# Splitting the first tile's u evacuation and hi/lo split into halves, with the surrounding start-up order on the scalar, vector and tensor engines

A Trainium2 kernel in raw Bass, reviewed for correctness before it was run.

## The reference

~~~python
import numpy as np
import jax
import jax.numpy as jnp
def _softmax(x, axis=-1):
    return jax.nn.softmax(x, axis=axis)
def _gelu(x):
    return jax.nn.gelu(x, approximate=True)
def _silu(x):
    return jax.nn.silu(x)
def _sigmoid(x):
    return jax.nn.sigmoid(x)
def _layernorm(x, axis=-1, eps=1e-05):
    m = jnp.mean(x, axis=axis, keepdims=True)
    v = jnp.var(x, axis=axis, keepdims=True)
    return (x - m) / jnp.sqrt(v + eps)
def _scatter_add(tgt, idx, src, axis=0):
    return tgt.at[idx].add(src)
def _segment_sum(src, seg, n):
    return jax.ops.segment_sum(src, seg, n)
kernel_name = 'mk_cond_resid_d2_seqx_r8_4d8286'
def setup_inputs(seed: int=0):
    np.random.seed(seed)
    _w = jnp.asarray
    def _rec_inputs():
        import jax
        import jax.numpy as jnp
        _rk = jax.random.key(seed)
        x = -0.000125 + 0.9999 * jax.random.normal(jax.random.fold_in(_rk, 1), (64, 32, 512), jnp.float32)
        _lenS = 32 - jax.random.randint(jax.random.fold_in(_rk, 7), (64,), 0, max(1, 32 // 4) + 1, jnp.int32)
        _lenS2 = 32 - jax.random.randint(jax.random.fold_in(_rk, 8), (64,), 0, max(1, 32 // 4) + 1, jnp.int32)
        itok_B_3_7 = jax.random.randint(jax.random.fold_in(_rk, 11), (64,), 3, 8, jnp.int32)
        itok_B_0_15 = jax.random.randint(jax.random.fold_in(_rk, 12), (64,), 0, 16, jnp.int32)
        return (x, itok_B_3_7, itok_B_0_15)
    x, itok_B_3_7, itok_B_0_15 = _rec_inputs()
    def _L0_cond_setup():
        import jax, jax.numpy as jnp
        import numpy as np
        MAX_LORAS, OUT, IN = (8, 512, 512)
        B, S = (4, 256)
        key = jax.random.key(seed)
        k1, k2, k3 = jax.random.split(key, 3)
        x = jax.random.normal(k1, (B, S, IN), dtype=jnp.float32)
        weight = jax.random.normal(k2, (MAX_LORAS, OUT, IN), dtype=jnp.float32) * 0.02
        adapter_ids = jax.random.randint(k3, (B,), 0, MAX_LORAS, dtype=jnp.int32)
        return {'x': x, 'weight': weight, 'adapter_ids': adapter_ids}
    _L0_cond_all = _L0_cond_setup()
    _L0_cond_in = {k: v for k, v in _L0_cond_all.items() if k in ('weight',)}
    del _L0_cond_all
    def _L1_cond_setup():
        import jax, jax.numpy as jnp
        import numpy as np
        B, C, T = (64, 32, 512)
        S, D = (16, 32)
        key = jax.random.key(seed)
        k1, k2, k3 = jax.random.split(key, 3)
        x = jax.random.normal(k1, (B, C, T), dtype=jnp.float32)
        condition = jax.random.randint(k2, (B,), 0, S, dtype=jnp.int64)
        bound = float(np.sqrt(6.0 / C))
        weights = jax.random.uniform(k3, (S, C, D), dtype=jnp.float32, minval=-bound, maxval=bound)
        return {'x': x, 'condition': condition, 'weights': weights}
    _L1_cond_all = _L1_cond_setup()
    _L1_cond_in = {k: v for k, v in _L1_cond_all.items() if k in ('weights',)}
    del _L1_cond_all
    return {'x': x, 'itok_B_3_7': itok_B_3_7, 'itok_B_0_15': itok_B_0_15, 'L0_cond_weight': _L0_cond_in['weight'], 'L1_cond_weights': _L1_cond_in['weights']}
def reference(x, itok_B_3_7, itok_B_0_15, L0_cond_weight, L1_cond_weights):
    import jax
    import jax.numpy as jnp
    def _L0_cond_ref(x, weight, adapter_ids):
        import jax, jax.numpy as jnp
        import numpy as np
        MAX_LORAS, OUT, IN = (8, 512, 512)
        B, S = (4, 256)
        w = weight[adapter_ids]
        return jnp.einsum('bsi,boi->bso', x, w)
    def _L1_cond_ref(x, condition, weights):
        import jax, jax.numpy as jnp
        import numpy as np
        B, C, T = (64, 32, 512)
        S, D = (16, 32)
        W = weights[condition]
        return jnp.einsum('bct,bcd->bdt', x, W)
    x = x + _L0_cond_ref(x, L0_cond_weight, itok_B_3_7)
    x = x + _L1_cond_ref(x, itok_B_0_15, L1_cond_weights)
    return x
_drawn_inputs = setup_inputs
def setup_inputs(seed=0):
    import zlib
    import numpy as np
    out = dict(_drawn_inputs(seed))
    spreads = {}
    factors = {}
    for name, (base, spread) in spreads.items():
        noise = np.random.default_rng([zlib.crc32(name.encode()), seed]).standard_normal(out[name].shape)
        drawn = base * np.exp(spread * noise) if base else spread * noise
        out[name] = jnp.asarray(drawn.astype(out[name].dtype))
    for name, factor in factors.items():
        out[name] = (out[name] * factor).astype(out[name].dtype)
    return out
~~~

## The kernel before

This version passed the check below.

~~~python
from contextlib import ExitStack
import concourse.bass as bass
import numpy as np
from concourse import mybir
F32 = mybir.dt.float32
BF16 = mybir.dt.bfloat16
F32R = mybir.dt.float32r
I32 = mybir.dt.int32
U32 = mybir.dt.uint32
ALU = mybir.AluOpType
AX = mybir.AxisListType
P = 128
BATCH, CH, STEPS = 64, 32, 512
ADAPTERS, CONDS = 8, 16
ROWS = BATCH * CH
SLOTS = P // CH
CHUNKS = STEPS // P
MIN_TILES = BATCH // SLOTS
MAX_TILES = (BATCH + ADAPTERS * (SLOTS - 1)) // SLOTS
GROUP = 4
WARM_UP = 16
LOOPS = (MIN_TILES - GROUP) // GROUP
C_SLOT = 0
C_BEFORE = C_SLOT + MAX_TILES * SLOTS
C_XROW = C_BEFORE + BATCH
C_WROW = C_XROW + 1
C_IDENT = C_WROW + 1
C_MASK = C_IDENT + P
C_BLOCK = C_MASK + SLOTS
C_END = C_BLOCK + CH
I_ADAPTER, I_COND, I_ALL = C_IDENT, C_IDENT + 1, C_IDENT + 2
HEAD = I_ALL + BATCH
M_USED = 0
M_N_USED = M_USED + ADAPTERS
M_N_TILES = M_N_USED + 1
M_PLACE = M_N_TILES + 1
M_NEW = M_PLACE + MAX_TILES
M_END = M_NEW + MAX_TILES
def constants():
    c = np.zeros((P, C_END), np.float32)
    row = np.arange(P)
    c[:, C_SLOT:C_BEFORE] = np.arange(MAX_TILES * SLOTS)
    c[:, C_BEFORE:C_XROW] = np.arange(BATCH) < row[:, None]
    c[:, C_XROW] = ROWS + row % CH
    c[:, C_WROW] = row % CH
    c[:, C_IDENT:C_MASK] = np.eye(P)
    c[:, C_MASK:C_BLOCK] = row[:, None] // CH == np.arange(SLOTS)
    c[:, C_BLOCK:C_END] = row[:, None] % CH == np.arange(CH)
    return c
def build(nc, x, head, w0, w1, const, out):
    with ExitStack() as ctx:
        def sb(name, shape, dt=F32):
            return ctx.enter_context(nc.sbuf_tensor(name, shape, dt))
        def sem(name):
            return ctx.enter_context(nc.semaphore(name))
        w_raw = sb("w_raw", [P, GROUP, CHUNKS * STEPS])
        w_hi = sb("w_hi", [P, ADAPTERS, CHUNKS * STEPS], F32R)
        w_lo = sb("w_lo", [P, ADAPTERS, CHUNKS * STEPS], F32R)
        x_tile = sb("x_tile", [P, GROUP, STEPS])
        w1_rows = sb("w1_rows", [P, GROUP, CH])
        w1_eye = sb("w1_eye", [P, 2, CH])
        block = sb("block", [P, 2, P])
        u_hi = sb("u_hi", [P, 2, CHUNKS * P], F32R)
        u_lo = sb("u_lo", [P, 2, CHUNKS * P], F32R)
        z_tile = sb("z_tile", [P, 2, STEPS])
        head_sb = sb("head_sb", [P, HEAD], I32)
        const_sb = sb("const_sb", [P, C_END - C_IDENT])
        ones = sb("ones", [BATCH, P], BF16)
        zeros = sb("zeros", [P, STEPS], BF16)
        ones_row = sb("ones_row", [P, ADAPTERS])
        onehot = sb("onehot", [BATCH, ADAPTERS], BF16)
        below = sb("below", [BATCH, ADAPTERS])
        same_before = sb("same_before", [BATCH, BATCH])
        rank = sb("rank", [BATCH, 1])
        batch_at = sb("batch_at", [BATCH, SLOTS, P], BF16)
        cond_at = sb("cond_at", [BATCH, SLOTS, P], BF16)
        tiles = sb("tiles", [P, ADAPTERS], I32)
        tiles_end = sb("tiles_end", [1, ADAPTERS])
        present = sb("present", [1, ADAPTERS])
        places_end = sb("places_end", [1, ADAPTERS])
        named = sb("named", [1, ADAPTERS])
        at_place = sb("at_place", [1, ADAPTERS, ADAPTERS])
        base_terms = sb("base_terms", [BATCH, ADAPTERS])
        base = sb("base", [BATCH, 1])
        in_slot = sb("in_slot", [BATCH, MAX_TILES * SLOTS], BF16)
        x_index = sb("x_index", [P, MAX_TILES], U32)
        w1_index = sb("w1_index", [P, MAX_TILES], U32)
        last_tile = sb("last_tile", [1, 1])
        act_dummy = sb("act_dummy", [1, 1])
        tile_no = sb("tile_no", [1, MAX_TILES])
        ended = sb("ended", [1, MAX_TILES, ADAPTERS])
        later_place = sb("later_place", [1, MAX_TILES])
        meta = sb("meta", [1, M_END], I32)
        counts_ps = ctx.enter_context(nc.psum_tensor("counts_ps", [P, ADAPTERS], F32))
        batch_ps = ctx.enter_context(nc.psum_tensor("batch_ps", [P, MAX_TILES], F32))
        cond_ps = ctx.enter_context(nc.psum_tensor("cond_ps", [P, MAX_TILES], F32))
        u_ps = [ctx.enter_context(nc.psum_tensor(f"u_ps{i}", [P, CHUNKS * P], F32)) for i in range(2)]
        z_ps = [ctx.enter_context(nc.psum_tensor(f"z_ps{i}", [P, STEPS], F32)) for i in range(2)]
        head_landed = sem("head_landed")
        rest_landed = sem("rest_landed")
        chunk_landed = [sem(f"chunk_landed{i}") for i in range(CHUNKS)]
        weight_landed = [sem(f"weight_landed{i}") for i in range(ADAPTERS)]
        weights_in = sem("weights_in")
        x_landed = [sem(f"x_landed{i}") for i in range(GROUP)]
        w1_landed = [sem(f"w1_landed{i}") for i in range(GROUP)]
        rows_asked = sem("rows_asked")
        rows_zeroed = sem("rows_zeroed")
        table_step = sem("table_step")
        zeros_set = sem("zeros_set")
        onehot_ready = sem("onehot_ready")
        counts_ready = sem("counts_ready")
        in_slot_ready = sem("in_slot_ready")
        batch_ready = sem("batch_ready")
        cond_ready = sem("cond_ready")
        zeroed = sem("zeroed")
        cond_zeroed = sem("cond_zeroed")
        batch_at_ready = sem("batch_at_ready")
        cond_at_ready = sem("cond_at_ready")
        used_ready = sem("used_ready")
        index_ready = sem("index_ready")
        meta_ready = sem("meta_ready")
        eye_added = sem("eye_added")
        w_hi_ready = sem("w_hi_ready")
        w_split = sem("w_split")
        w1_eye_ready = sem("w1_eye_ready")
        block_ready = sem("block_ready")
        u_ready = sem("u_ready")
        u_hi_ready = sem("u_hi_ready")
        u_split = sem("u_split")
        z_ready = sem("z_ready")
        z_copied = sem("z_copied")
        z_stored = [sem(f"z_stored{i}") for i in range(2)]
        def const_of(start, width, rows=P):
            if start < C_IDENT:
                return head_sb[0:rows, start:start + width].bitcast(F32)
            return const_sb[0:rows, start - C_IDENT:start - C_IDENT + width]
        def id_of(start, width=1):
            return head_sb[0:BATCH, start:start + width]
        def entry(eng, at, largest, least=0):
            return eng.value_load(meta[0:1, at:at + 1] if isinstance(at, int) else meta[0:1, bass.ds(at, 1)],
                                  min_val=least, max_val=largest)
        def chunk_of(parts, k, c):
            at = slice(c * STEPS, (c + 1) * STEPS)
            return parts[:, k, at] if isinstance(k, int) else parts[:, bass.ds(k, 1), at].squeeze(1)
        def chunk_count(k, c):
            return k * CHUNKS + (c + 1)
        def first_for(eng, g, r):
            return entry(eng, M_NEW + GROUP * g + r, ADAPTERS - 1)
        def slot_rows(at):
            rows = at[:].rearrange("b j (i c) -> b (j i) c", c=CH)
            return rows[:, 0:SLOTS * SLOTS:SLOTS + 1, :]
        def known(g, r, least):
            return not isinstance(g, int) or GROUP * g + r >= least
        def pair_uses(g, r):
            return 2 * g + r // 2
        prog = ctx.enter_context(nc.Block())
        @prog.sync
        def _(sp):
            sp.dma_start(head_sb[:], head).then_inc(head_landed, 16)
            sp.dma_start(const_sb[:], const).then_inc(rest_landed, 16)
            sp.wait_ge(used_ready, 1)
            which = entry(sp, M_USED, ADAPTERS - 1)
            for c in range(CHUNKS):
                sp.dma_start(chunk_of(w_raw, 0, c),
                             w0[bass.ds(which, 1), :, c * STEPS:(c + 1) * STEPS].rearrange("a p n -> p (a n)")
                             ).then_inc(chunk_landed[c], 16)
            sp.wait_ge(meta_ready, 1)
            n_used = entry(sp, M_N_USED, ADAPTERS, 1)
            def pass_on(k):
                sp.wait_ge(weight_landed[k], 32)
                sp.sem_inc(weights_in, 1)
            def load_from(k):
                with sp.If(n_used > k):
                    if k >= GROUP:
                        sp.wait_ge(w_split, chunk_count(k - GROUP, CHUNKS - 1))
                    which = entry(sp, M_USED + k, ADAPTERS - 1)
                    for h in range(2):
                        if k == 1 or h == 0:
                            sp.wait_ge(rows_asked, 2 + h if k == 1 else k + 2)
                        half = slice(h * CHUNKS // 2 * STEPS, (h + 1) * CHUNKS // 2 * STEPS)
                        sp.dma_start(w_raw[:, k % GROUP, half],
                                     w0[bass.ds(which, 1), :, half].rearrange("a p n -> p (a n)")
                                     ).then_inc(weight_landed[k], 16)
                    if k > 1:
                        pass_on(k - 1)
                    if k + 1 < ADAPTERS:
                        load_from(k + 1)
                    else:
                        pass_on(k)
                if k > 1:
                    with sp.Else():
                        pass_on(k - 1)
            load_from(1)
        @prog.gpsimd
        def _(pool):
            nc.gpsimd.memset(batch_at[:], 0.0).then_inc(zeroed, 1)
            nc.gpsimd.memset(ones[:], 1.0)
            pool.wait_ge(zeroed, 1)
            nc.gpsimd.iota(slot_rows(batch_at), pattern=[[0, SLOTS], [0, CH]], base=-BATCH,
                           channel_multiplier=1,
                           allow_small_or_imprecise_dtypes=True).then_inc(batch_at_ready, 1)
            nc.gpsimd.memset(x_tile[:], 0.0).then_inc(rows_zeroed, 1)
            pool.wait_ge(rows_zeroed, 1)
            def gather_x(t):
                if t >= GROUP:
                    pool.wait_ge(u_ready, t - GROUP + 1)
                nc.gpsimd.indirect_dma_start(
                    x_tile[:, t % GROUP, :], None, x,
                    bass.IndirectOffsetOnAxis(ap=x_index[:, t:t + 1], axis=0),
                    bounds_check=ROWS - 1, oob_is_err=False,
                    engine_sem=rows_asked).then_inc(x_landed[t % GROUP], 16)
            def gather_w1(t):
                if t >= GROUP:
                    pool.wait_ge(w1_eye_ready, t - GROUP + 1)
                nc.gpsimd.indirect_dma_start(
                    w1_rows[:, t % GROUP, :], None, w1,
                    bass.IndirectOffsetOnAxis(ap=w1_index[:, t:t + 1], axis=0),
                    bounds_check=CONDS * CH - 1, oob_is_err=False).then_inc(w1_landed[t % GROUP], 16)
            def scatter(t):
                pool.wait_ge(z_copied, t + 1)
                nc.gpsimd.indirect_dma_start(
                    out, bass.IndirectOffsetOnAxis(ap=x_index[:, t:t + 1], axis=0),
                    z_tile[:, t % 2, :], None,
                    bounds_check=ROWS - 1, oob_is_err=False).then_inc(z_stored[t % 2], 16)
            def step(t):
                gather_w1(t + GROUP)
                gather_x(t + GROUP)
                if t >= 1:
                    scatter(t - 1)
            def from_tile(t):
                def finish():
                    for last in range(t - 1, t + GROUP):
                        scatter(last)
                    for parity in range(2):
                        pool.wait_ge(z_stored[parity], 16 * ((t + GROUP + 1 - parity) // 2))
                if t + GROUP == MAX_TILES:
                    finish()
                    return
                with pool.If(n_tiles > t + GROUP):
                    step(t)
                    from_tile(t + 1)
                with pool.Else():
                    finish()
            pool.wait_ge(index_ready, 1)
            gather_w1(0)
            pool.wait_ge(index_ready, 2)
            gather_x(0)
            for t in range(1, GROUP):
                gather_w1(t)
                gather_x(t)
            for t in range(MIN_TILES - GROUP):
                step(t)
            pool.wait_ge(meta_ready, 1)
            n_tiles = entry(pool, M_N_TILES, MAX_TILES, MIN_TILES)
            from_tile(MIN_TILES - GROUP)
        @prog.scalar
        def _(act):
            act.wait_ge(zeros_set, 1)
            nc.scalar.copy(act_dummy[:], zeros[0:1, 0:1])
            act.wait_ge(cond_zeroed, 1)
            act.wait_ge(head_landed, 16)
            nc.scalar.copy(slot_rows(cond_at),
                           id_of(I_COND).unsqueeze(2).broadcast_to([BATCH, SLOTS, CH])).then_inc(cond_at_ready, 1)
            def chunk_hi(k, c):
                nc.scalar.copy(chunk_of(w_hi, k, c), chunk_of(w_raw, k % GROUP, c)).then_inc(w_hi_ready, 1)
            def hi_of(k):
                with act.If(k > 0):
                    act.wait_ge(eye_added, k + CHUNKS)
                    for c in range(CHUNKS):
                        chunk_hi(k, c)
            def u_high(g, r):
                act.wait_ge(u_ready, GROUP * g + r + 1)
                nc.scalar.copy(u_hi[:, r % 2, :], u_ps[r % 2][:]).then_inc(u_hi_ready, 1)
            def z_out(g, r):
                act.wait_ge(z_ready, GROUP * g + r + 1)
                if known(g, r, 2):
                    act.wait_ge(z_stored[r % 2], 16 * pair_uses(g, r))
                nc.scalar.copy(z_tile[:, r % 2, :], z_ps[r % 2][:]).then_inc(z_copied, 1)
            def step(g, r, k=None):
                more = not isinstance(g, int) or r + 2 < MAX_TILES
                if more and k is None:
                    k = first_for(act, g, r + 2)
                if known(g, r, 1):
                    z_out(g, r - 1)
                u_high(g, r + 1)
                if more:
                    hi_of(k)
            def from_tile(t):
                def finish():
                    z_out(0, t - 1)
                    z_out(0, t)
                if t + 1 == MAX_TILES:
                    finish()
                    return
                with act.If(n_tiles > t + 1):
                    step(0, t)
                    from_tile(t + 1)
                with act.Else():
                    finish()
            act.wait_ge(meta_ready, 1)
            n_tiles = entry(act, M_N_TILES, MAX_TILES, MIN_TILES)
            k1, k2 = first_for(act, 0, 1), first_for(act, 0, 2)
            for c in range(CHUNKS):
                if c == CHUNKS - 1:
                    u_high(0, 0)
                act.wait_ge(eye_added, c + 1)
                chunk_hi(0, c)
            hi_of(k1)
            step(0, 0, k2)
            for r in range(1, GROUP):
                step(0, r)
            with act.Fori(1, LOOPS) as g:
                for r in range(GROUP):
                    step(g, r)
            for t in range(GROUP * LOOPS, MIN_TILES - 1):
                step(0, t)
            from_tile(MIN_TILES - 1)
        @prog.vector
        def _(dve):
            marked = [0]
            def mark(ins):
                marked[0] += 1
                ins.then_inc(table_step, 1)
                return marked[0]
            def after(step):
                dve.wait_ge(table_step, step)
            v = nc.vector
            v.memset(zeros[:], 0.0).then_inc(zeros_set, 1)
            v.memset(cond_at[:], 0.0).then_inc(cond_zeroed, 1)
            ones_set = mark(v.memset(ones_row[:], 1.0))
            dve.wait_ge(head_landed, 16)
            adapter_no = const_of(C_SLOT, ADAPTERS, BATCH)
            v.tensor_scalar(onehot[:], adapter_no, id_of(I_ADAPTER), None, ALU.is_equal).then_inc(onehot_ready, 1)
            mark(v.tensor_scalar(below[:], adapter_no, id_of(I_ADAPTER), None, ALU.is_lt))
            ranked = mark(v.scalar_tensor_tensor(same_before[:], id_of(I_ALL, BATCH), id_of(I_ADAPTER),
                                                 const_of(C_BEFORE, BATCH, BATCH), ALU.is_equal, ALU.mult,
                                                 accum_out=rank[:]))
            dve.wait_ge(counts_ready, 1)
            tiled = mark(v.tensor_scalar(tiles[:], counts_ps[:], 1.0 / SLOTS, 0.5 - 0.5 / SLOTS,
                                         ALU.mult, ALU.add))
            seen = mark(v.tensor_scalar(present[:], counts_ps[0:1, :], 0.0, None, ALU.is_gt))
            after(tiled)
            based = mark(v.scalar_tensor_tensor(base_terms[:], tiles[0:BATCH, :], float(SLOTS), below[:],
                                                ALU.mult, ALU.mult, accum_out=base[:]))
            after(seen)
            placed = mark(v.tensor_tensor_scan(places_end[:], ones_row[0:1, :], present[:], 0.0,
                                               ALU.mult, ALU.add))
            after(based)
            v.tensor_scalar(in_slot[:], const_of(C_SLOT, MAX_TILES * SLOTS, BATCH), rank[:], base[:],
                            ALU.subtract, ALU.is_equal).then_inc(in_slot_ready, 1)
            naming = mark(v.tensor_tensor(named[:], present[:], const_of(C_SLOT, ADAPTERS, 1), ALU.mult))
            sq = [1, ADAPTERS, ADAPTERS]
            after(placed)
            matched = mark(v.tensor_tensor(at_place[:],
                                           const_of(C_SLOT + 1, ADAPTERS, 1).unsqueeze(2).broadcast_to(sq),
                                           places_end[:].unsqueeze(1).broadcast_to(sq), ALU.is_equal))
            tiled_to = mark(v.tensor_tensor_scan(tiles_end[:], ones_row[0:1, :], tiles[0:1, :], 0.0,
                                                 ALU.mult, ALU.add))
            after(matched)
            matched = mark(v.tensor_tensor(at_place[:], at_place[:],
                                           named[:].unsqueeze(1).broadcast_to(sq), ALU.mult))
            dve.wait_ge(cond_ready, 1)
            v.tensor_scalar(w1_index[:], cond_ps[:], float(CH), const_of(C_WROW, 1), ALU.mult,
                            ALU.add).then_inc(index_ready, 1)
            dve.wait_ge(batch_ready, 1)
            v.tensor_scalar(x_index[:], batch_ps[:], float(CH), const_of(C_XROW, 1), ALU.mult,
                            ALU.add).then_inc(index_ready, 1)
            after(matched)
            with nc.allow_low_precision(reason="small whole numbers"):
                v.tensor_reduce(meta[:, M_USED:M_USED + ADAPTERS], at_place[:], AX.X,
                                ALU.add).then_inc(used_ready, 1)
            after(tiled_to)
            lasting = mark(v.tensor_scalar(last_tile[:], tiles_end[:, ADAPTERS - 1:ADAPTERS], -1.0, None,
                                           ALU.add))
            mark(v.tensor_copy(meta[:, M_N_TILES:M_N_TILES + 1], tiles_end[:, ADAPTERS - 1:ADAPTERS]))
            mark(v.tensor_copy(meta[:, M_N_USED:M_N_USED + 1], places_end[:, ADAPTERS - 1:ADAPTERS]))
            after(lasting)
            after(mark(v.tensor_scalar(tile_no[:], const_of(C_SLOT, MAX_TILES, 1), last_tile[:], None, ALU.min)))
            wide = [1, MAX_TILES, ADAPTERS]
            after(mark(v.tensor_tensor(ended[:], tiles_end[:].unsqueeze(1).broadcast_to(wide),
                                       tile_no[:].unsqueeze(2).broadcast_to(wide), ALU.is_le)))
            after(mark(v.tensor_tensor(ended[:], ended[:], present[:].unsqueeze(1).broadcast_to(wide),
                                       ALU.mult)))
            with nc.allow_low_precision(reason="small whole numbers"):
                counted = mark(v.tensor_reduce(meta[:, M_PLACE:M_PLACE + MAX_TILES], ended[:], AX.X, ALU.add))
            after(counted)
            place, new = (slice(m + 1, m + MAX_TILES) for m in (M_PLACE, M_NEW))
            after(mark(v.tensor_tensor(later_place[:, 1:], meta[:, place],
                                       meta[:, M_PLACE:M_PLACE + MAX_TILES - 1], ALU.is_gt)))
            v.tensor_tensor(meta[:, new], meta[:, place], later_place[:, 1:], ALU.mult).then_inc(meta_ready, 1)
            def add_eye(k, chunks=range(CHUNKS)):
                whole = w_raw[:, k, :] if isinstance(k, int) else w_raw[:, bass.ds(k % GROUP, 1), :].squeeze(1)
                blocks = whole.rearrange("p (m c) -> p m c", c=P)
                diag = blocks[:, chunks.start * (CHUNKS + 1):(chunks.stop - 1) * (CHUNKS + 1) + 1:CHUNKS + 1, :]
                v.tensor_tensor(diag, diag, const_of(C_IDENT, P).unsqueeze(1).broadcast_to([P, len(chunks), P]),
                                ALU.add).then_inc(eye_added, 1)
            def chunk_lo(k, c):
                dve.wait_ge(w_hi_ready, chunk_count(k, c))
                v.tensor_tensor(chunk_of(w_lo, k, c), chunk_of(w_raw, k % GROUP, c),
                                chunk_of(w_hi, k, c).bitcast(F32), ALU.subtract).then_inc(w_split, 1)
            def eye_of(k):
                with dve.If(k > 0):
                    dve.wait_ge(weights_in, k)
                    add_eye(k)
            def lo_of(k):
                with dve.If(k > 0):
                    for c in range(CHUNKS):
                        chunk_lo(k, c)
            def diagonal(g, r):
                t, buf = GROUP * g + r, r % GROUP
                dve.wait_ge(w1_landed[buf], 16 * (g + r // GROUP + 1))
                v.tensor_tensor(w1_eye[:, r % 2, :], w1_rows[:, buf, :], const_of(C_BLOCK, CH),
                                ALU.add).then_inc(w1_eye_ready, 1)
                dve.wait_ge(w1_eye_ready, t + 1)
                if known(g, r, 2):
                    dve.wait_ge(u_ready, t - 1)
                shape = [P, SLOTS, CH]
                v.tensor_tensor(block[:, r % 2, :].rearrange("p (j d) -> p j d", d=CH),
                                w1_eye[:, r % 2, :].unsqueeze(1).broadcast_to(shape),
                                const_of(C_MASK, SLOTS).unsqueeze(2).broadcast_to(shape),
                                ALU.mult).then_inc(block_ready, 1)
            def u_low(g, r):
                t = GROUP * g + r
                dve.wait_ge(u_hi_ready, t + 1)
                if known(g, r, 2):
                    dve.wait_ge(z_ready, t - 1)
                v.tensor_tensor(u_lo[:, r % 2, :], u_ps[r % 2][:], u_hi[:, r % 2, :].bitcast(F32),
                                ALU.subtract).then_inc(u_split, 1)
            def step(g, r, k2=None, k3=None):
                if k2 is None:
                    k2, k3 = first_for(dve, g, r + 2), first_for(dve, g, r + 3)
                u_low(g, r + 1)
                diagonal(g, r + 3)
                if isinstance(g, int) and GROUP * g + r == 0:
                    eye_of(k2)
                lo_of(k2)
                eye_of(k3)
            def from_tile(t):
                k2 = first_for(dve, 0, t + 2)
                def finish():
                    lo_of(k2)
                    with dve.If(n_tiles > t + 2):
                        u_low(0, t + 2)
                u_low(0, t + 1)
                if t + 3 == MAX_TILES:
                    finish()
                    return
                with dve.If(n_tiles > t + 3):
                    diagonal(0, t + 3)
                    lo_of(k2)
                    eye_of(first_for(dve, 0, t + 3))
                    from_tile(t + 1)
                with dve.Else():
                    finish()
            dve.wait_ge(meta_ready, 1)
            n_tiles = entry(dve, M_N_TILES, MAX_TILES, MIN_TILES)
            k1, k2, k3 = (first_for(dve, 0, t) for t in (1, 2, 3))
            dve.wait_ge(rest_landed, 16)
            for c in range(CHUNKS):
                dve.wait_ge(chunk_landed[c], 16)
                add_eye(0, range(c, c + 1))
                if c == 1:
                    diagonal(0, 0)
                if c >= 1:
                    chunk_lo(0, c - 1)
            u_low(0, 0)
            diagonal(0, 1)
            chunk_lo(0, CHUNKS - 1)
            diagonal(0, 2)
            eye_of(k1)
            lo_of(k1)
            step(0, 0, k2, k3)
            for r in range(1, GROUP):
                step(0, r)
            with dve.Fori(1, LOOPS) as g:
                for r in range(GROUP):
                    step(g, r)
            for t in range(GROUP * LOOPS, MIN_TILES - 3):
                step(0, t)
            from_tile(MIN_TILES - 3)
        @prog.tensor
        def _(pe):
            pe.wait_ge(batch_at_ready, 1)
            pe.wait_ge(onehot_ready, 1)
            nc.tensor.matmul(counts_ps[:], ones[:], onehot[:]).then_inc(counts_ready, 1)
            pe.wait_ge(in_slot_ready, 1)
            slot_of = in_slot[:].rearrange("b (t j) -> b j t", j=SLOTS)
            def in_rows(result, values, ready):
                for j in range(SLOTS):
                    last = nc.tensor.matmul(result[:], values[:, j, :], slot_of[:, j, :],
                                            start=(j == 0), stop=(j == SLOTS - 1))
                last.then_inc(ready, 1)
            pe.wait_ge(cond_at_ready, 1)
            in_rows(cond_ps, cond_at, cond_ready)
            in_rows(batch_ps, batch_at, batch_ready)
            pe.wait_ge(zeros_set, 1)
            for _ in range(WARM_UP):
                nc.tensor.matmul(z_ps[0][:], zeros[:, 0:P], zeros[:])
            def stage1(g, r):
                t, buf = GROUP * g + r, r % GROUP
                pe.wait_ge(x_landed[buf], 16 * (g + r // GROUP + 1))
                pe.wait_ge(block_ready, t + 1)
                if known(g, r, 2):
                    pe.wait_ge(u_split, t - 1)
                for c in range(CHUNKS):
                    last = nc.tensor.matmul(u_ps[r % 2][:, c * P:(c + 1) * P],
                                            x_tile[:, buf, c * P:(c + 1) * P], block[:, r % 2, :])
                last.then_inc(u_ready, 1)
            def stage2(g, r):
                t = GROUP * g + r
                first = isinstance(g, int) and t == 0
                if not first:
                    place = entry(pe, M_PLACE + t, ADAPTERS - 1)
                if first:
                    pe.wait_ge(u_hi_ready, 1)
                else:
                    pe.wait_ge(u_split, t + 1)
                    pe.wait_ge(w_split, chunk_count(place, CHUNKS - 1))
                if known(g, r, 2):
                    pe.wait_ge(z_copied, t - 1)
                for c in range(CHUNKS):
                    if first:
                        pe.wait_ge(w_split, c + 1)
                    if first and c == CHUNKS // 2:
                        stage1(0, 1)
                    for n, (u, w) in enumerate(((u_hi, w_hi), (u_hi, w_lo), (u_lo, w_hi))):
                        at = slice(c * STEPS, (c + 1) * STEPS)
                        if first and c == 0 and u is u_lo:
                            pe.wait_ge(u_split, 1)
                        last = nc.tensor.matmul(z_ps[r % 2][:], u[:, r % 2, c * P:(c + 1) * P],
                                                w[:, 0, at] if first else w[:, bass.ds(place, 1), at],
                                                start=(c == 0 and n == 0), stop=(c == CHUNKS - 1 and n == 2))
                last.then_inc(z_ready, 1)
            def step(g, r):
                stage1(g, r + 1)
                stage2(g, r)
            def from_tile(t):
                if t + 1 == MAX_TILES:
                    stage2(0, t)
                    return
                with pe.If(n_tiles > t + 1):
                    step(0, t)
                    from_tile(t + 1)
                with pe.Else():
                    stage2(0, t)
            stage1(0, 0)
            stage2(0, 0)
            pe.wait_ge(meta_ready, 1)
            n_tiles = entry(pe, M_N_TILES, MAX_TILES, MIN_TILES)
            for r in range(1, GROUP):
                step(0, r)
            with pe.Fori(1, LOOPS) as g:
                for r in range(GROUP):
                    step(g, r)
            for t in range(GROUP * LOOPS, MIN_TILES - 1):
                step(0, t)
            from_tile(MIN_TILES - 1)
def kernel(x, itok_B_3_7, itok_B_0_15, L0_cond_weight, L1_cond_weights):
    import concourse.bacc as bacc
    from concourse.bass_utils import run_bass_kernel_spmd
    x = np.ascontiguousarray(x)
    id0, id1 = np.asarray(itok_B_3_7), np.asarray(itok_B_0_15)
    const = constants()
    head = np.zeros((P, HEAD), np.int32)
    head[:, :C_IDENT] = const[:, :C_IDENT].view(np.int32)
    head[:BATCH, I_ADAPTER], head[:BATCH, I_COND], head[:BATCH, I_ALL:] = id0, id1, id0
    w0 = np.asarray(L0_cond_weight).transpose(0, 2, 1).reshape(ADAPTERS, CHUNKS, P, STEPS).transpose(0, 2, 1, 3)
    arrays = {
        "x": x.reshape(ROWS, STEPS),
        "head": head,
        "w0": np.ascontiguousarray(w0).reshape(ADAPTERS, P, CHUNKS * STEPS),
        "w1": np.ascontiguousarray(np.asarray(L1_cond_weights).reshape(CONDS * CH, CH)),
        "const": np.ascontiguousarray(const[:, C_IDENT:]),
    }
    nc = bacc.Bacc("TRN2", target_bir_lowering=False, num_devices=1)
    args = {n: nc.dram_tensor(n, a.shape, mybir.dt.from_np(a.dtype), kind="ExternalInput").ap()
            for n, a in arrays.items()}
    out = nc.dram_tensor("out", (ROWS, STEPS), F32, kind="ExternalOutput").ap()
    build(nc, out=out, **args)
    done = run_bass_kernel_spmd(nc, [arrays], core_ids=[0])
    return done.results[0]["out"].reshape(BATCH, CH, STEPS)
~~~

## The change

The change shortens the start-up path to the first output tile. The tensor engine signals after half of the first tile's stage 1 matmuls, so the scalar engine can copy that half of u and the vector engine can form its low part while the rest is still being produced. Stage 2 then starts on chunks 0 and 1 with the first half and waits for the full split only before chunk 2. The remaining w_lo chunks are reordered around this work, and the load of `n_tiles` moves to just before the loops.

~~~diff
--- before.py
+++ after.py
@@ -126,8 +126,11 @@
         block_ready = sem("block_ready")
         u_ready = sem("u_ready")
         u_hi_ready = sem("u_hi_ready")
         u_split = sem("u_split")
+        u_half_ready = sem("u_half_ready")
+        u_hi_half_ready = sem("u_hi_half_ready")
+        u_half_split = sem("u_half_split")
         z_ready = sem("z_ready")
         z_copied = sem("z_copied")
         z_stored = [sem(f"z_stored{i}") for i in range(2)]
         def const_of(start, width, rows=P):
@@ -145,8 +148,9 @@
         def chunk_count(k, c):
             return k * CHUNKS + (c + 1)
         def first_for(eng, g, r):
             return entry(eng, M_NEW + GROUP * g + r, ADAPTERS - 1)
+        first_half, last_half = slice(0, CHUNKS // 2 * P), slice(CHUNKS // 2 * P, CHUNKS * P)
         def slot_rows(at):
             rows = at[:].rearrange("b j (i c) -> b (j i) c", c=CH)
             return rows[:, 0:SLOTS * SLOTS:SLOTS + 1, :]
         def known(g, r, least):
@@ -297,19 +301,22 @@
                     from_tile(t + 1)
                 with act.Else():
                     finish()
             act.wait_ge(meta_ready, 1)
-            n_tiles = entry(act, M_N_TILES, MAX_TILES, MIN_TILES)
             k1, k2 = first_for(act, 0, 1), first_for(act, 0, 2)
             for c in range(CHUNKS):
                 if c == CHUNKS - 1:
-                    u_high(0, 0)
+                    act.wait_ge(u_half_ready, 1)
+                    nc.scalar.copy(u_hi[:, 0, first_half], u_ps[0][:, first_half]).then_inc(u_hi_half_ready, 1)
+                    act.wait_ge(u_ready, 1)
+                    nc.scalar.copy(u_hi[:, 0, last_half], u_ps[0][:, last_half]).then_inc(u_hi_ready, 1)
                 act.wait_ge(eye_added, c + 1)
                 chunk_hi(0, c)
             hi_of(k1)
             step(0, 0, k2)
             for r in range(1, GROUP):
                 step(0, r)
+            n_tiles = entry(act, M_N_TILES, MAX_TILES, MIN_TILES)
             with act.Fori(1, LOOPS) as g:
                 for r in range(GROUP):
                     step(g, r)
             for t in range(GROUP * LOOPS, MIN_TILES - 1):
@@ -452,27 +459,33 @@
                     from_tile(t + 1)
                 with dve.Else():
                     finish()
             dve.wait_ge(meta_ready, 1)
-            n_tiles = entry(dve, M_N_TILES, MAX_TILES, MIN_TILES)
             k1, k2, k3 = (first_for(dve, 0, t) for t in (1, 2, 3))
             dve.wait_ge(rest_landed, 16)
             for c in range(CHUNKS):
                 dve.wait_ge(chunk_landed[c], 16)
                 add_eye(0, range(c, c + 1))
                 if c == 1:
                     diagonal(0, 0)
-                if c >= 1:
+                if 1 <= c < CHUNKS - 1:
                     chunk_lo(0, c - 1)
-            u_low(0, 0)
+            chunk_lo(0, CHUNKS - 3)
+            for half, high, split in ((first_half, u_hi_half_ready, u_half_split),
+                                      (last_half, u_hi_ready, u_split)):
+                dve.wait_ge(high, 1)
+                v.tensor_tensor(u_lo[:, 0, half], u_ps[0][:, half], u_hi[:, 0, half].bitcast(F32),
+                                ALU.subtract).then_inc(split, 1)
             diagonal(0, 1)
+            chunk_lo(0, CHUNKS - 2)
             chunk_lo(0, CHUNKS - 1)
             diagonal(0, 2)
             eye_of(k1)
             lo_of(k1)
             step(0, 0, k2, k3)
             for r in range(1, GROUP):
                 step(0, r)
+            n_tiles = entry(dve, M_N_TILES, MAX_TILES, MIN_TILES)
             with dve.Fori(1, LOOPS) as g:
                 for r in range(GROUP):
                     step(g, r)
             for t in range(GROUP * LOOPS, MIN_TILES - 3):
@@ -504,16 +517,18 @@
                     pe.wait_ge(u_split, t - 1)
                 for c in range(CHUNKS):
                     last = nc.tensor.matmul(u_ps[r % 2][:, c * P:(c + 1) * P],
                                             x_tile[:, buf, c * P:(c + 1) * P], block[:, r % 2, :])
+                    if isinstance(g, int) and t == 0 and c == CHUNKS // 2 - 1:
+                        last.then_inc(u_half_ready, 1)
                 last.then_inc(u_ready, 1)
             def stage2(g, r):
                 t = GROUP * g + r
                 first = isinstance(g, int) and t == 0
                 if not first:
                     place = entry(pe, M_PLACE + t, ADAPTERS - 1)
                 if first:
-                    pe.wait_ge(u_hi_ready, 1)
+                    pe.wait_ge(u_hi_half_ready, 1)
                 else:
                     pe.wait_ge(u_split, t + 1)
                     pe.wait_ge(w_split, chunk_count(place, CHUNKS - 1))
                 if known(g, r, 2):
@@ -522,12 +537,13 @@
                     if first:
                         pe.wait_ge(w_split, c + 1)
                     if first and c == CHUNKS // 2:
                         stage1(0, 1)
+                        pe.wait_ge(u_split, 1)
                     for n, (u, w) in enumerate(((u_hi, w_hi), (u_hi, w_lo), (u_lo, w_hi))):
                         at = slice(c * STEPS, (c + 1) * STEPS)
                         if first and c == 0 and u is u_lo:
-                            pe.wait_ge(u_split, 1)
+                            pe.wait_ge(u_half_split, 1)
                         last = nc.tensor.matmul(z_ps[r % 2][:], u[:, r % 2, c * P:(c + 1) * P],
                                                 w[:, 0, at] if first else w[:, bass.ds(place, 1), at],
                                                 start=(c == 0 and n == 0), stop=(c == CHUNKS - 1 and n == 2))
                 last.then_inc(z_ready, 1)
~~~

## The check

The check is the build for the chip, then a run in the instruction-level simulator with its race detector on. The run must end, and the outputs must be finite and agree with the reference within bounds. The ways it can end:

A. it passes
B. a data race: two accesses to the same memory (SBUF, PSUM or DRAM) that nothing orders, a PSUM bank conflict among them
C. a semaphore race: a wait that different increments can meet, or an increment or clear that is not ordered with a wait and can change what the wait sees
D. deadlock or hang: instructions wait on each other for ever, whether the build finds the cycle, the simulator stops, or the run times out
E. NaN or inf turns up in an output or on the way
F. wrong values: finite, but they differ from the reference by more than the check allows
G. a read of memory that was never written or still holds another tile's data, or an access out of bounds
H. the build refuses the kernel: no space, an operand or instruction that the hardware rules do not allow, or a check of the builder such as low-precision accumulation
I. the chip stops the program with an error

## The review, before the run

**Least trusted: the `chunk_lo` calls for adapter 0 and the `w_split` count.** `CHUNKS = 512 // 128 = 4`.
- In the loop, `if 1 <= c < CHUNKS - 1: chunk_lo(0, c - 1)` runs for c = 1 and c = 2, giving chunks 0 and 1.
- The next line, `chunk_lo(0, CHUNKS - 3)`, is chunk 1 again.
- After `diagonal(0, 1)` come chunks 2 and 3.

The issued order is 0, 1, 1, 2, 3, so `w_split` receives five increments where every consumer assumes four.

PE in `stage2(0, 0)` waits `pe.wait_ge(w_split, c + 1)`.
- **c = 2:** the wait for 3 is met by the repeated chunk 1. PE then waits for `block_ready` 2 and `u_split` 1, and DVE issues both before `chunk_lo(0, 2)`. The `(u_hi, w_lo)` matmul therefore reads `w_lo[:, 0, 1024:1536]` with no order against DVE's write.
- **c = 3:** the wait for 4 is met by chunk 2. Neither DVE's write of `w_lo` chunk 3 nor ACT's write of `w_hi` chunk 3 is ordered before the read.

The offset persists.
- For place 1, `chunk_count(place, CHUNKS - 1)` is 8, but its last chunk brings the count to 9. The wait's value is one chunk short for every adapter.
- SP's reuse wait `sp.wait_ge(w_split, chunk_count(k - GROUP, CHUNKS - 1))` is also one short. It can reload `w_raw` while the last `chunk_lo` of the old adapter still reads it.

By rough timing the values may still come out right. `chunk_lo(0, 2)` takes about 0.7 µs and starts with `stage1(0, 1)`, whose four fp32 matmuls run before PE reaches the data. A detector that follows ordering still sees a race.

The rewrite of `w_lo` chunk 1 itself is covered: PE passes `u_half_split` at c = 0, and DVE increments that after the repeat.

**Second place: the bank of `u_ps[0]`.** `[P, 512]` fp32 is exactly one 2 KiB bank.
- PE increments `u_half_ready` after c = 1 and goes on writing columns 256–511.
- ACT, released by `act.wait_ge(u_half_ready, 1)`, reads columns 0–255 of the same bank on the same partitions. The Trainium skill's PSUM page says two engines on one bank and quadrant collide even at disjoint columns.
- Next, DVE reads the first half after `u_hi_half_ready` while ACT may read the last half after `u_ready`. That is a second unordered pair on the bank.

The old code had PE, ACT and DVE strictly in turn here. This conflict comes earlier in the run than the `w_lo` one.

**Checked and found safe**
- `u_half_ready`, `u_hi_half_ready` and `u_half_split` each get one increment and one awaited value. The guard `isinstance(g, int) and t == 0` fires only in `stage1(0, 0)`.
- `u_ready`, `u_hi_ready` and `u_split` still get one increment for tile 0, so later counts of them hold.
- `u_lo` halves: chunks 0–1 wait `u_half_split`, and chunks 2–3 wait `u_split`. `u_hi`'s last half is covered through `u_split`, because DVE waited `u_hi_ready`.
- Reuse of `u_ps[0]` by tile 2 waits `u_split` 1, which follows both DVE reads and both ACT copies.
- No wait cycle: `diagonal(0, 0)` precedes DVE's wait on `u_hi_half_ready`. ACT needs only `eye_added` and PE's stage 1. `diagonal(0, 1)` needs nothing from PE's stage 2.
- `n_tiles` is loaded after `meta_ready` and before `from_tile`, its only user.
- Every `w_split` wait is exceeded, never starved, so the extra increment causes no hang.
- All `w_split` increments come from DVE in order, so this is not a semaphore race.
- Shapes, the F32R bitcasts and the half slices match the earlier whole-tile forms.
- The later `start=True` matmuls clear only written-bits, not the first half's data.

Chances: A 5, B 85, C 2, D 1, E 2, F 2, G 2, H 1, I 0.

Forecast: B

## The result

The version failed with a data race.

~~~text
RaceCondition: Single-core race (core 0)
WRITE(w_lo) without proper synchronization with prior op WRITE(w_lo) which is DVE instruction #34, but this WRITE is only synchronized with DVE instructions through #30.
Prior Instruction I-2234 : DVE TensorTensor wait:S[w_hi_ready]>=2 out=[dt.float32r@w_lo_set+512:[[16384, 128], [1, 512]]] in=[dt.float32@w_raw_set+512:[[8192, 128], [1, 512]], dt.float32@w_hi_set+512:[[16384, 128], [1, 512]]] op=AluOpType.subtract  update:S[w_split]++1
Current Instruction I-2238 : DVE TensorTensor wait:S[w_hi_ready]>=2 out=[dt.float32r@w_lo_set+512:[[16384, 128], [1, 512]]] in=[dt.float32@w_raw_set+512:[[8192, 128], [1, 512]], dt.float32@w_hi_set+512:[[16384, 128], [1, 512]]] op=AluOpType.subtract  update:S[w_split]++1
~~~

## The repair

A later version passed the same check. Against the failing version:

~~~diff
--- before.py
+++ after.py
@@ -94,6 +94,7 @@
         counts_ps = ctx.enter_context(nc.psum_tensor("counts_ps", [P, ADAPTERS], F32))
         batch_ps = ctx.enter_context(nc.psum_tensor("batch_ps", [P, MAX_TILES], F32))
         cond_ps = ctx.enter_context(nc.psum_tensor("cond_ps", [P, MAX_TILES], F32))
+        u_last_ps = ctx.enter_context(nc.psum_tensor("u_last_ps", [P, CHUNKS // 2 * P], F32))
         u_ps = [ctx.enter_context(nc.psum_tensor(f"u_ps{i}", [P, CHUNKS * P], F32)) for i in range(2)]
         z_ps = [ctx.enter_context(nc.psum_tensor(f"z_ps{i}", [P, STEPS], F32)) for i in range(2)]
         head_landed = sem("head_landed")
@@ -308,7 +309,7 @@
                     act.wait_ge(u_half_ready, 1)
                     nc.scalar.copy(u_hi[:, 0, first_half], u_ps[0][:, first_half]).then_inc(u_hi_half_ready, 1)
                     act.wait_ge(u_ready, 1)
-                    nc.scalar.copy(u_hi[:, 0, last_half], u_ps[0][:, last_half]).then_inc(u_hi_ready, 1)
+                    nc.scalar.copy(u_hi[:, 0, last_half], u_last_ps[:]).then_inc(u_hi_ready, 1)
                 act.wait_ge(eye_added, c + 1)
                 chunk_hi(0, c)
             hi_of(k1)
@@ -469,11 +470,10 @@
                     diagonal(0, 0)
                 if 1 <= c < CHUNKS - 1:
                     chunk_lo(0, c - 1)
-            chunk_lo(0, CHUNKS - 3)
-            for half, high, split in ((first_half, u_hi_half_ready, u_half_split),
-                                      (last_half, u_hi_ready, u_split)):
+            for half, whole, high, split in ((first_half, u_ps[0][:, first_half], u_hi_half_ready, u_half_split),
+                                             (last_half, u_last_ps[:], u_hi_ready, u_split)):
                 dve.wait_ge(high, 1)
-                v.tensor_tensor(u_lo[:, 0, half], u_ps[0][:, half], u_hi[:, 0, half].bitcast(F32),
+                v.tensor_tensor(u_lo[:, 0, half], whole, u_hi[:, 0, half].bitcast(F32),
                                 ALU.subtract).then_inc(split, 1)
             diagonal(0, 1)
             chunk_lo(0, CHUNKS - 2)
@@ -516,9 +516,12 @@
                 if known(g, r, 2):
                     pe.wait_ge(u_split, t - 1)
                 for c in range(CHUNKS):
-                    last = nc.tensor.matmul(u_ps[r % 2][:, c * P:(c + 1) * P],
-                                            x_tile[:, buf, c * P:(c + 1) * P], block[:, r % 2, :])
-                    if isinstance(g, int) and t == 0 and c == CHUNKS // 2 - 1:
+                    result = u_ps[r % 2][:, c * P:(c + 1) * P]
+                    first = isinstance(g, int) and t == 0
+                    if first and c >= CHUNKS // 2:
+                        result = u_last_ps[:, (c - CHUNKS // 2) * P:(c - CHUNKS // 2 + 1) * P]
+                    last = nc.tensor.matmul(result, x_tile[:, buf, c * P:(c + 1) * P], block[:, r % 2, :])
+                    if first and c == CHUNKS // 2 - 1:
                         last.then_inc(u_half_ready, 1)
                 last.then_inc(u_ready, 1)
             def stage2(g, r):
~~~

## Which parts matter

Each of these was run through the same check:

- only the part of the repair at lines 97 to 97 (from `u_ps = [ctx.enter_context(nc.psum_tensor(f"u_ps{i}", [P, CHUNKS * P], `) of the failing version: failed with a data race, as before
- the repair without its part at lines 311 to 311 (from `nc.scalar.copy(u_hi[:, 0, last_half], u_ps[0][:, last_half]).then_inc(`) of the failing version: read memory that it had not written, or went out of bounds ("RuntimeError: Attempt to read data for psum tensor u_ps0 (id: 5) accessed memory that's uninitialized")
- the repair without its part at lines 472 to 476 (from `chunk_lo(0, CHUNKS - 3)`) of the failing version: read memory that it had not written, or went out of bounds ("RuntimeError: Attempt to read data for psum tensor u_ps0 (id: 5) accessed memory that's uninitialized")
- the repair without its part at lines 519 to 521 (from `last = nc.tensor.matmul(u_ps[r % 2][:, c * P:(c + 1) * P],`) of the failing version: read memory that it had not written, or went out of bounds ("RuntimeError: Attempt to read data for psum tensor u_last_ps (id: 4) accessed memory that's uninitialized")

## Why

**The fault.** It is one line in the vector engine's start-up code: `chunk_lo(0, CHUNKS - 3)`. `CHUNKS` is 4, so this is `chunk_lo(0, 1)`. The loop above it, under `if 1 <= c < CHUNKS - 1:`, has already run `chunk_lo(0, 0)` at c = 1 and `chunk_lo(0, 1)` at c = 2. Chunk 1 of `w_lo` is therefore written twice.

**How the message comes about.** Both printed instructions have the same output, `w_lo_set+512`, which is `c * STEPS` for c = 1. Both have the same wait, `w_hi_ready` >= 2, which is `chunk_count(0, 1)`.

Counting the DVE instructions in code order, without waits and register loads, the write that sets `meta_ready` is #27. The next ones are:
- #28: `add_eye` for c = 0.
- #29: `add_eye` for c = 1.
- #30 and #31: the two writes of `diagonal(0, 0)`.
- #32: `chunk_lo(0, 0)`.
- #33: `add_eye` for c = 2.
- #34: `chunk_lo(0, 1)`.
- #35: `add_eye` for c = 3.
- #36: the repeat of `chunk_lo(0, 1)`.

The last wait of DVE on its own work before the repeat is `dve.wait_ge(w1_eye_ready, t + 1)` in `diagonal(0, 0)`. It covers #30. The repeat's wait on `w_hi_ready` goes through ACT, which had waited for `eye_added` >= 2, that is #29. So DVE is known complete only through #30, and nothing orders #36 after #34. These are the two numbers that the tool prints. The detector does not take DVE's program order as order between these two writes.

**Other consequences of the repeat.** It also gives `w_split` a fifth increment for adapter 0. Later waits on that count, in PE and in SP, can then pass one chunk early. The printed message reports nothing of that kind.

**What the repair does.**
- It deletes the repeated call. This removes the reported pair and brings `w_split` back to four increments per adapter. It is a cure: the call did nothing that was needed.
- It puts the last half of the first tile's u in a new tensor, `u_last_ps`. PE's later writes then no longer share `u_ps[0]` with ACT's early copy, and ACT's second copy no longer shares it with DVE's first subtraction.

The new tensor has nothing to do with the printed message. The allocation alone "failed with a data race, as before".

The other three partial runs failed on reads of unwritten PSUM, because writers and readers of the last half must move together. Without the part at line 311, ACT still reads `u_ps[0]`. Without lines 472 to 476, DVE does. Without lines 519 to 521, PE never writes `u_last_ps`.

The run without lines 472 to 476 still contains the repeat, yet it reports the unwritten read. It therefore says nothing for or against the repeat.

The move of `n_tiles` is in both the failing and the passing version and plays no part.

**Not settled.** No run deletes the repeated call alone. Whether that would pass, or would next be refused for the shared bank of `u_ps[0]`, is not run. A wait before the repeat would order the two writes but leave the fifth increment in place (not run).

## On a chip

The reported pair by itself should do little harm, since by the code both writes put the same difference of unchanged inputs in the same place. The extra `w_split` increment could let PE read a chunk of `w_lo` or `w_hi` before it is written, or let SP reload `w_raw` early, depending on timing; this rests on the code alone and was not run on a chip. If PE, ACT and DVE do overlap in the bank of `u_ps[0]`, the Trainium skill's page "PSUM — Partial Sum Buffer" describes a collision error and wrong data.

## The review in hindsight

The letter was right, and the review found the line. It evaluated `CHUNKS - 3`, listed the order 0, 1, 1, 2, 3 and saw the fifth `w_split` increment.

It then missed the pair that the tool reported: "The rewrite of `w_lo` chunk 1 itself is covered: PE passes `u_half_split` at c = 0, and DVE increments that after the repeat." That step checked only the reader on PE. It took for granted that two DVE writes to the same bytes are ordered by the DVE queue.

The code hints that this should not be assumed, and the tool's message confirms it for the detector. `diagonal` waits on `w1_eye_ready`, which DVE itself raises, before it reads `w1_eye`, and the table code puts `after(...)` between dependent DVE instructions. No such wait stands between the two `chunk_lo(0, 1)` calls.

Of the `u_ps[0]` bank conflict the review said: "This conflict comes earlier in the run than the `w_lo` one." Against PE's early read of `w_lo`, which it meant, that agrees with the code order. The tool reported the repeated write, and no run shows whether the bank conflict would be reported.

## What to carry to other kernels

When a loop's work is partly moved out of it, evaluate every index by hand and list the calls in order; each chunk should appear once and the semaphore total should match what the waiters assume. On the vector engine, treat a second write to the same bytes as a hazard that needs a wait or an explicit drain, because the race detector here did not accept program order. When a buffer's half moves to another PSUM tensor, move the writer and every reader together: each partial version that moved some but not all failed on a read of unwritten memory.
